# A change to a kernel

A Trainium2 kernel in Tile for eight cores. Each change is traced through the code before it is run; then its result is given, and at the end why.

## The inputs

From the reference program:

~~~python
kernel_name = 'mk_adj_preln_d1_adj_r2_481446'
_drawn_inputs = setup_float32
def setup_float32(seed: int=0):
    np.random.seed(seed)
    _w = jnp.asarray
    def _rec_inputs():
        import jax
        import jax.numpy as jnp
        _gk = jax.random.key(0)
        x = 7.22e-05 + 1 * jax.random.normal(jax.random.fold_in(_gk, 1), (64, 128, 1024), jnp.float32)
        _a = jax.random.bernoulli(jax.random.fold_in(_gk, 2), 0.125, (128, 128))
        _a = jnp.logical_or(_a, jnp.swapaxes(_a, -1, -2))
        _a = jnp.logical_or(_a, jnp.eye(128, dtype=bool))
        _af = _a.astype(jnp.float32)
        _af = _af * jax.random.uniform(jax.random.fold_in(_gk, 3), (128, 128), jnp.float32, 0.05, 0.27663)
        adj = _af
        return (x, adj)
    x, adj = _rec_inputs()
    def _L0_gnn_setup():
        import jax, jax.numpy as jnp
        import numpy as np
        N, B, T = (1024, 16, 128)
        key = jax.random.key(0)
        k1, k2, k3, k4 = jax.random.split(key, 4)
        x = jax.random.normal(k1, (B, T, N), dtype=jnp.float32)
        weight = jax.random.normal(k2, (T, T), dtype=jnp.float32) * (1.0 / np.sqrt(T))
        bias = jax.random.normal(k3, (T,), dtype=jnp.float32) * 0.01
        u = jax.random.uniform(k4, (N * N, 2), dtype=jnp.float32, minval=1e-06, maxval=1.0 - 1e-06)
        gumbel = -jnp.log(-jnp.log(u))
        return {'x': x, 'weight': weight, 'bias': bias, 'gumbel': gumbel}
    _L0_gnn_all = _L0_gnn_setup()
    _L0_gnn_in = {k: v for k, v in _L0_gnn_all.items() if k in ('bias', 'gumbel')}
    del _L0_gnn_all
    return {'x': x, 'adj': adj, 'L0_gnn_bias': _L0_gnn_in['bias'], 'L0_gnn_gumbel': _L0_gnn_in['gumbel']}
def setup_float32(seed=0):
    import zlib
    import numpy as np
    out = dict(_drawn_inputs(seed))
    spreads = {}
    factors = {'L0_gnn_bias': 8.0, 'L0_gnn_gumbel': 3.781}
    for name, (base, spread) in spreads.items():
        noise = np.random.default_rng([zlib.crc32(name.encode()), seed]).standard_normal(out[name].shape)
        drawn = base * np.exp(spread * noise) if base else spread * noise
        out[name] = jnp.asarray(drawn.astype(out[name].dtype))
    for name, factor in factors.items():
        out[name] = (out[name] * factor).astype(out[name].dtype)
    return out
def setup_inputs():
    return {k: jnp.asarray(v).astype(jnp.bfloat16) for k, v in setup_float32(0).items()}
~~~

## The kernel

This version passes the check below.

~~~python
from concourse import mybir
import concourse.bass as bass
from concourse.libnrt import ArmIdentity, get_dma_mask_from_physical
BF = mybir.dt.bfloat16
F32 = mybir.dt.float32
F16 = mybir.dt.float16
OP = mybir.AluOpType
ACT = mybir.ActivationFunctionType
ET = mybir.EngineType
GROUPS = [list(range(8))]
B, T, N, NB, NA = 8, 128, 1024, 8, 4
PACK = 2048.0
ROUND = 1.5 * 2.0 ** 34
def input_shard_spec():
    return {"x": (("core_a", "core_b", "hbm"), None, None)}
def _rank_map():
    table = {}
    for k in range(128):
        arm = ArmIdentity(k, n=128)
        table[arm.logical] = arm.pa
    return table
def kernel(tc, ins, outs):
    nc = tc.nc
    out = outs[0]
    x, wt, bias, gum = ins["x"], ins["adj"], ins["L0_gnn_bias"], ins["L0_gnn_gumbel"]
    phys = _rank_map()
    def pieces(b):
        n = (4, 4, 2, 2, 2, 1, 1, 1)[b]
        return [(i * N // n, (i + 1) * N // n) for i in range(n)]
    def n_sem(bs):
        return sum(len(pieces(b)) for b in bs)
    def links(rs):
        return sum(
            bin(get_dma_mask_from_physical(phys[r].phys, phys[0].phys)).count("1") for r in rs
        )
    ov = out[:, :, :].rearrange("(r b) t n -> b t r n", b=B)
    near_r, far_r, all_r = (1, 4), (4, 8), (1, 8)
    def own(b, lo, hi):
        nc.sync.dma_start(out=out[b][:, lo:hi], in_=xt[b][:, lo:hi])
    def others(oc, sem, slot, b, lo, hi, rr):
        src = slot[:, rr[0] - 1:rr[1] - 1, lo:hi]
        oc.wait_inc(sem, links(range(*rr)), acquire=[src])
        nc.sync.dma_start(out=ov[b][:, rr[0]:rr[1], lo:hi], in_=src)
    def ship(oc, bs, slot, sems, entry):
        for arm in tc.SwitchCoreId([ET.Pool], n=128):
            me = arm.logical % 8
            if me == 0:
                oc.wait_entry_barrier(synchronizes=entry)
                continue
            to = phys[arm.logical - me]
            mask = get_dma_mask_from_physical(arm.pa.phys, to.phys)
            for b in bs:
                for lo, hi in pieces(b):
                    oc.remote_dma(
                        slot(b)[:, me - 1, lo:hi], xt[b][:, lo:hi],
                        remote_sem=sems[b, lo][0 if me < 4 else 1],
                        pid=to.pnc, routing_id=to.rid, dma_engine_mask=mask,
                    )
    keep = tc.sbuf_pool(name="keep", bufs=1)
    keep_p = keep.__enter__()
    psum = tc.psum_pool(name="psum", bufs=4)
    psum_p = psum.__enter__()
    def bank(shape=(128, 512), dt=F32):
        return psum_p.tile(list(shape), dt, name="ps", tag="ps")
    def xbank():
        return psum_p.tile([128, 512], F32, name="px", tag="px")
    xt = [keep_p.tile([128, N], BF, name=f"x{b}") for b in range(B)]
    xw = keep_p.tile([128, NB, B, 128], BF, name="xw")
    wg = [keep_p.tile([128, 8, 256], BF, name=f"wg{q}") for q in range(4)]
    dvg = keep_p.tile([128, 8], F32, name="dvg")
    dbg = keep_p.tile([128, 8, 128], BF, name="dbg")
    bias_s = keep_p.tile([128, 1], BF, name="bias_s")
    bias_f = keep_p.tile([128, 1], F32, name="bias_f")
    wk = [keep_p.tile([128, 256], BF, name=f"wk{q}") for q in range(4)]
    ident = keep_p.tile([128, 128], BF, name="ident")
    ones_b = keep_p.tile([128, 128], BF, name="ones_b")
    recv_a = keep_p.tile([128, NA, 7, N], BF, name="recv_a")
    fin_pool = tc.sbuf_pool(name="fin", bufs=2)
    fin = fin_pool.__enter__()
    pro = tc.sbuf_pool(name="pro", bufs=1)
    pro_p = pro.__enter__()
    def sb(name, shape, dt=BF):
        return pro_p.tile(list(shape), dt, name=name)
    part = sb("part", [128, 8, 128])
    e1 = sb("e1", [128, 8, 128])
    xn_own = sb("xn_own", [128, 128])
    xn = sb("xn", [128, 8, 128])
    dp = sb("dp", [128, 8], F32)
    dvb = sb("dvb", [128, 8])
    dpg = sb("dpg", [128, 8, 8], F32)
    g_own = [sb(f"g_own{q}", [128, 128], F16) for q in range(4)]
    g = [sb(f"g{q}", [128, 8, 128], F16) for q in range(4)]
    w_s = sb("w_s", [128, 128])
    for b in range(B):
        nc.sync.dma_start(out=xt[b][:], in_=x[b])
    nc.sync.dma_start(out=w_s[:], in_=wt[:, :])
    eps_t = sb("eps_t", [128, 1], F32)
    tiny_t = sb("tiny_t", [128, 1], F32)
    warm = sb("warm", [128, 1], F32)
    nc.vector.memset(eps_t[:], 1e-5)
    nc.vector.memset(tiny_t[:], 1e-30)
    nc.scalar.activation(warm[:], eps_t[:], ACT.Abs_reciprocal_sqrt)
    nident = sb("nident", [128, 128])
    big = sb("big", [128, 128])
    unround_t = sb("unround_t", [128, 1], F32)
    nc.vector.memset(unround_t[:], -ROUND / PACK)
    nc.vector.memset(ones_b[:], 1.0)
    def eye(t, v):
        nc.gpsimd.memset(t, 0.0)
        nc.gpsimd.affine_select(
            out=t, in_=t, pattern=[[-1, 128]], compare_op=OP.not_equal,
            fill=v, base=0, channel_multiplier=1,
        )
    with tc.collective(
        replica_groups=GROUPS,
        shared_outs=[e1[:], xn[:], *[t[:] for t in g], *[w[:] for w in wg], dpg[:], recv_a[:]],
        sems=12 + 4 + n_sem(range(NA)),
    ) as cc:
      with tc.manual_schedule(engines={ET.PE, ET.Activation, ET.DVE, ET.Pool}):
        s = cc.sems
        pid = nc.partition_id()
        grow = sb("grow", [128, N, 2])
        gcol = sb("gcol", [128, NB, 128, 2])
        gv = gum[:, :].rearrange("(i j) c -> i (j c)", j=N)
        nc.sync.dma_start(
            out=grow[:].rearrange("p j c -> p (j c)"), in_=gv[bass.ds(pid * 128, 128), :]
        )
        nc.sync.dma_start(
            out=gcol[:].rearrange("p m j c -> p m (j c)"),
            in_=gv.rearrange("(m p) f -> p m f", p=128)[:, :, bass.ds(pid * 256, 256)],
        )
        nc.sync.dma_start(out=bias_s[:], in_=bias[:].rearrange("(p f) -> p f", f=1))
        eye(ident[:], 1.0)
        eye(nident[:], -1.0)
        eye(big[:], PACK)
        h = [sb(f"h{b}", [128, N]) for b in range(B)]
        wb = [sb(f"wb{b}", [128, 128]) for b in range(B)]
        diag = [sb(f"diag{b}", [128, 128]) for b in range(B)]
        spans = ((0, 224), (224, 512), (512, 736), (736, 1024))
        pavg = [bank((128, hi - lo)) for lo, hi in spans]
        negm = sb("negm", [128, B], F32)
        ssq = sb("ssq", [128, B], F32)
        rstd = sb("rstd", [128, B], F32)
        piv = sb("piv", [128, 2, 2], F32)
        stats = sb("stats", [128, 2, 6], F32)
        mv = sb("mv", [128, 2], F32)
        junk_v = sb("junk_v", [128, N])
        junk_a = sb("junk_a", [128, N])
        pend = []
        def xw_mm(b):
            for c in range(2):
                pxw = xbank()
                for mm in range(4):
                    m = c * 4 + mm
                    nc.tensor.matmul(
                        pxw[:, mm * 128:(mm + 1) * 128], h[b][:, m * 128:(m + 1) * 128], wb[b][:],
                        start=True, stop=True,
                    )
                pend.append((b, c, pxw))
        def xw_evac(n, eng=None):
            for _ in range(n):
                b, c, pxw = pend.pop(0)
                o, i = xw[:, c * 4:c * 4 + 4, b, :], pxw[:].rearrange("p (m o) -> p m o", m=4)
                if eng is nc.vector:
                    nc.vector.tensor_copy(o, i)
                else:
                    nc.scalar.copy(o, i)
        def col(t, b):
            return t[:, b:b + 1]
        def scaled(dst, src, b):
            nc.gpsimd.tensor_tensor(dst, src, col(rstd, b).to_broadcast([128, 128]), OP.mult)
        def total(b):
            nc.vector.tensor_scalar(
                junk_v[:], xt[b][:], -1.0 / N, 0.0, OP.mult, OP.add, accum_out=col(negm, b)
            )
        def square(b, shift):
            nc.scalar.activation(
                junk_a[:], xt[b][:], ACT.Square, bias=shift, accum_out=col(ssq, b)
            )
        def relu(b):
            nc.vector.tensor_scalar(h[b][:], xt[b][:], col(negm, b), 0.0, OP.add, OP.max)
        def root(s0, s1):
            nc.scalar.activation(
                rstd[:, s0:s1], ssq[:, s0:s1], ACT.Abs_reciprocal_sqrt, bias=eps_t[:], scale=1.0 / N
            )
        def avg_mm(b):
            for ps, (lo, hi) in zip(pavg, spans):
                nc.tensor.matmul(
                    ps[:], diag[b][:], h[b][:, lo:hi], start=(b == 1), stop=(b == 7)
                )
        d_row = sb("d_row", [128, N], F32)
        def keep_warm(n, src, ps):
            for _ in range(n):
                nc.tensor.matmul(ps[:], ident[:], src, start=True, stop=True)
        keep_warm(12, xt[0][:, 0:512], xbank())
        for b in range(2):
            nc.vector.tensor_scalar(piv[:, 0, b:b + 1], xt[b][:, 0:1], -1.0, None, OP.mult)
            square(b, piv[:, 0, b:b + 1])
            total(b)
            if b == 0:
                nc.gpsimd.tensor_scalar(h[0][:], xt[0][:], negm[:, 0:1], 0.0, OP.add, OP.max)
        nc.vector.tensor_tensor(piv[:, 1, :], piv[:, 0, :], negm[:, 0:2], OP.subtract)
        total(2)
        nc.vector.tensor_tensor(piv[:, 0, :], piv[:, 1, :], piv[:, 1, :], OP.mult)
        relu(1)
        nc.vector.scalar_tensor_tensor(
            ssq[:, 0:2], piv[:, 0, :], -float(N), ssq[:, 0:2], OP.mult, OP.add
        )
        nc.vector.tensor_scalar(ssq[:, 0:2], ssq[:, 0:2], 0.0, None, OP.max)
        total(3)
        square(2, col(negm, 2))
        root(0, 2)
        square(3, col(negm, 3))
        nc.vector.bn_stats(stats[:, 0, :], xt[4][:, 0:512])
        total(5)
        square(5, col(negm, 5))
        nc.vector.bn_stats(stats[:, 1, :], xt[4][:, 512:1024])
        total(6)
        root(2, 4)
        square(6, col(negm, 6))
        nc.vector.bn_aggr(mv[:], stats[:].rearrange("p k f -> p (k f)"))
        relu(2)
        nc.vector.tensor_scalar(col(ssq, 4), mv[:, 1:2], float(N), None, OP.mult)
        nc.vector.tensor_scalar(col(negm, 4), mv[:, 0:1], -1.0, None, OP.mult)
        total(7)
        root(4, 7)
        square(7, col(negm, 7))
        root(7, 8)
        relu(3)
        relu(4)
        relu(5)
        relu(6)
        relu(7)
        nc.vector.tensor_scalar(diag[7][:], ident[:], col(rstd, 7), None, OP.mult)
        for b in range(2):
            scaled(diag[b][:], ident[:], b)
        for b in range(2):
            scaled(wb[b][:], w_s[:], b)
        for b in range(2, 7):
            scaled(diag[b][:], ident[:], b)
        for b in range(2, 5):
            scaled(wb[b][:], w_s[:], b)
        for b in (1, 0):
            avg_mm(b)
        for b in range(2):
            xw_mm(b)
        for b in range(2, 8):
            avg_mm(b)
        pf = part[:].rearrange("p s f -> p (s f)")
        for i, (lo, hi) in enumerate(spans):
            (nc.scalar.copy if i % 2 else nc.vector.tensor_copy)(pf[:, lo:hi], pavg[i][:])
        inc = cc.remote_dma_broadcast_einops(
            e1[:], part[:], remote_sem=s[0], rearrange="R p S f -> S p R f"
        )
        cc.wait_inc(s[0], inc, acquire=[e1[:]])
        nc.gpsimd.tensor_tensor(d_row[:], grow[:, :, 1], grow[:, :, 0], OP.subtract)
        thr_row = sb("thr_row", [128, N], F32)
        pts = []
        for c in range(2):
            pt = bank()
            for mm in range(4):
                m = c * 4 + mm
                o = pt[:, mm * 128:(mm + 1) * 128]
                nc.tensor.matmul(o, gcol[:, m, :, 1], ident[:], start=True, stop=False)
                nc.tensor.matmul(o, gcol[:, m, :, 0], nident[:], start=False, stop=True)
            pts.append(pt)
        xw_evac(4)
        xw_mm(2)
        pa = bank([128, 128])
        for r in range(8):
            nc.tensor.matmul(pa[:], ident[:], e1[:, r, :], start=(r == 0), stop=(r == 7))
        sq = sb("sq", [128, 128])
        nrm = sb("nrm", [128, 128], F32)
        nc.scalar.activation(sq[:], pa[:], ACT.Square)
        pss = bank([128, 128])
        nc.tensor.matmul(pss[:], ones_b[:], sq[:], start=True, stop=True)
        nc.scalar.activation(nrm[:], pss[:], ACT.Abs_reciprocal_sqrt, bias=tiny_t[:])
        nc.vector.scalar_tensor_tensor(xn_own[:], nrm[:], 1.0 / 64e-12, pa[:], OP.min, OP.mult)
        inc = cc.remote_dma_broadcast_einops(
            xn[:], xn_own[:], remote_sem=s[1], repeat="R p f -> S p R f"
        )
        cc.wait_inc(s[1], inc, acquire=[xn[:]])
        nc.gpsimd.tensor_copy(bias_f[:], bias_s[:])
        for b in range(5, 8):
            scaled(wb[b][:], w_s[:], b)
        for c in range(2):
            nc.vector.tensor_tensor(
                thr_row[:, c * 512:(c + 1) * 512], d_row[:, c * 512:(c + 1) * 512], pts[c][:], OP.min
            )
        sl = thr_row[:, bass.ds(pid * 128, 128)]
        nc.vector.scalar_tensor_tensor(sl, ident[:], -1e30, sl, OP.mult, OP.add)
        xw_mm(3)
        xw_evac(2)
        xw_mm(4)
        xw_evac(4)
        nm_row = sb("nm_row", [128, N])
        adj = sb("adj", [128, N])
        nm_col = sb("nm_col", [128, NB, 128], F16)
        cnt = sb("cnt", [128, 6], F32)
        pcs = [bank() for _ in range(2)]
        pks = [bank() for _ in range(2)]
        pns = [xbank() for _ in range(2)]
        for c in range(2):
            nc.tensor.matmul(
                pcs[c][:], xn_own[:],
                xn[:, c * 4:c * 4 + 4, :].rearrange("p r f -> p (r f)"), start=True, stop=True,
            )
        keep_warm(1, h[2][:, 0:512], pks[0])
        for q in range(4):
            o = q % 2 * 256
            sl = slice(q * 256, q * 256 + 256)
            nc.vector.scalar_tensor_tensor(
                nm_row[:, sl], pcs[q // 2][:, o:o + 256], 1.0, thr_row[:, sl],
                OP.mult, OP.is_gt, accum_out=cnt[:, q:q + 1],
            )
        for q in range(4):
            pq = pks[q % 2][:, q // 2 * 128:q // 2 * 128 + 128]
            for c, w in enumerate((nident, big)):
                lo = (q * 2 + c) * 128
                nc.tensor.matmul(pq, w[:], nm_row[:, lo:lo + 128], start=(c == 0), stop=(c == 1))
            nc.scalar.copy(g_own[q][:], pq)
            inc = cc.remote_dma_broadcast_einops(
                g[q][:], g_own[q][:], remote_sem=s[2 + q], repeat="R p f -> S p R f"
            )
            cc.wait_inc(s[2 + q], inc, acquire=[g[q][:]])
            for m in (q * 2, q * 2 + 1):
                nc.tensor.matmul(
                    pns[q // 2][:, m % 4 * 128:m % 4 * 128 + 128],
                    nm_row[:, m * 128:m * 128 + 128], ident[:], start=True, stop=True,
                )
            if q == 2:
                nc.scalar.copy(
                    nm_col[:, 0:4, :], pns[0][:].rearrange("p (m f) -> p m f", m=4)
                )
        nc.scalar.copy(nm_col[:, 4:8, :], pns[1][:].rearrange("p (m f) -> p m f", m=4))
        xw_mm(5)
        xw_evac(2)
        nc.vector.tensor_reduce(cnt[:, 4:5], cnt[:, 0:4], mybir.AxisListType.X, OP.add)
        nc.vector.tensor_scalar(cnt[:, 5:6], cnt[:, 4:5], 1.0, -1e30, OP.is_le, OP.mult)
        for c in range(2):
            sl = slice(c * 512, c * 512 + 512)
            nc.vector.scalar_tensor_tensor(
                adj[:, sl], pcs[c][:], cnt[:, 5:6], d_row[:, sl], OP.add, OP.is_gt
            )
        sent = iter(s[7:12])
        def send_w(q, lo=0, hi=256):
            sem = next(sent)
            inc = cc.remote_dma_broadcast_einops(
                wg[q][:, :, lo:hi], wk[q][:, lo:hi], remote_sem=sem, repeat="R p f -> S p R f"
            )
            cc.wait_inc(sem, inc, acquire=[wg[q][:, :, lo:hi]])
        second = [sb(f"second{q}", [128, 128], F32) for q in range(4)]
        csq = [sb(f"csq{q}", [128, 256]) for q in range(4)]
        def weigh(q, lo, hi):
            nc.vector.tensor_tensor(
                wk[q][:, lo:hi], csq[q][:, lo:hi], adj[:, q * 256 + lo:q * 256 + hi], OP.mult
            )
        for q in range(4):
            pc = bank((128, 128))
            for r in range(8):
                nc.tensor.matmul(
                    pc[:], nm_col[:, r, :], g[q][:, r, :], start=(r == 0), stop=(r == 7)
                )
            first_m = sb(f"first{q}", [128, 128], F32)
            nc.vector.tensor_scalar(second[q][:], pc[:], PACK / 4, ROUND, OP.add, OP.add)
            if q in (1, 3):
                weigh(q - 1, 128, 256)
            nc.vector.scalar_tensor_tensor(
                first_m[:], second[q][:], ROUND, pc[:], OP.subtract, OP.subtract
            )
            if q in (1, 3):
                weigh(q - 1, 0, 128)
            if q == 1:
                send_w(0)
            if q == 2:
                weigh(1, 0, 256)
                send_w(1, 0, 128)
            nc.scalar.activation(
                csq[q][:, 128:256], second[q][:], ACT.Square, bias=unround_t[:], scale=1.0 / PACK
            )
            nc.scalar.activation(csq[q][:, 0:128], first_m[:], ACT.Square)
        weigh(3, 128, 256)
        weigh(3, 0, 128)
        xw_mm(6)
        xw_mm(7)
        pd = bank([128, 8])
        for k in range(NB):
            nc.tensor.matmul(
                pd[:, k:k + 1], wk[k // 2][:, (k % 2) * 128:(k % 2) * 128 + 128], ones_b[:, 0:1],
                start=True, stop=True,
            )
        nc.vector.tensor_copy(dp[:], pd[:])
        inc = cc.remote_dma_broadcast_einops(dpg[:], dp[:], remote_sem=s[6], repeat="R p f -> S p R f")
        cc.wait_inc(s[6], inc, acquire=[dpg[:]])
        send_w(1, 128, 256)
        for q in range(2, 4):
            send_w(q)
        keep_warm(4, nm_row[:, 0:512], bank())
        xw_evac(3)
        dd = sb("dd", [128, 4, 8], F32)
        nc.vector.tensor_reduce(
            dd[:, 0, :], dpg[:].rearrange("p r k -> p k r"), mybir.AxisListType.X, OP.add
        )
        nc.vector.tensor_scalar(dd[:, 1, :], dd[:, 0, :], 1.0, None, OP.max)
        nc.scalar.activation(dd[:, 2, :], dd[:, 1, :], ACT.Abs_reciprocal_sqrt)
        nc.vector.tensor_scalar(dd[:, 3, :], dd[:, 0, :], 1.0, None, OP.min)
        nc.vector.tensor_tensor(dvg[:], dd[:, 2, :], dd[:, 3, :], OP.mult)
        nc.vector.tensor_tensor(dvb[:], dd[:, 2, :], dd[:, 3, :], OP.mult)
        nc.gpsimd.tensor_tensor(
            xw[:, 7, 0], xw[:, 7, 0], dvg[:, 7:8].to_broadcast([128, 128]), OP.mult
        )
        for m in range(5):
            nc.vector.tensor_scalar(xw[:, m, 0], xw[:, m, 0], dvg[:, m:m + 1], None, OP.mult)
        for m in range(5, NB - 1):
            nc.scalar.activation(xw[:, m, 0], xw[:, m, 0], ACT.Copy, scale=dvg[:, m:m + 1])
        def part_mm(po, b, lo, hi, ms=range(8)):
            for q in range(lo // 256, hi // 256):
                for m in ms:
                    nc.tensor.matmul(
                        po[:, q * 256 - lo:q * 256 - lo + 256],
                        xw[:, m, b, :], wg[q][:, m, :],
                        start=(m == ms[0]), stop=(m == ms[-1]),
                    )
        def finish(po, b, lo, hi):
            tmp = fin.tile([128, 512], F32, name="tmp")
            nc.vector.tensor_tensor(
                tmp[:, 0:hi - lo], po[:, 0:hi - lo],
                dbg[:, lo // 128:hi // 128, :].rearrange("p r f -> p (r f)"), OP.mult,
            )
            xs = xt[b][:, lo:hi]
            nc.vector.scalar_tensor_tensor(xs, tmp[:, 0:hi - lo], bias_f[:], xs, OP.add, OP.add)
        def cuts(b):
            n = 256 if b < 2 else 512
            return [(lo, lo + n) for lo in range(0, N, n)]
        first = [(0, q * 256, q * 256 + 256) for q in range(4)]
        banks = {}
        dbb = [bank() for _ in range(2)]
        def spread(r0, r1):
            c = r0 // 4
            for r in range(r0, r1):
                nc.tensor.matmul(
                    dbb[c][:, (r - c * 4) * 128:(r - c * 4 + 1) * 128],
                    dvb[:, r:r + 1].to_broadcast([128, 128]), ident[:], start=True, stop=True,
                )
            o = (r0 - c * 4) * 128
            nc.scalar.copy(
                dbg[:, r0:r1, :].rearrange("p r f -> p (r f)"), dbb[c][:, o:o + (r1 - r0) * 128]
            )
        spread(0, 2)
        for i, p in enumerate(first):
            banks[p] = bank() if i < 2 else xbank()
            part_mm(banks[p], *p, ms=(0, 5, 1, 7, 2, 6, 3, 4) if i == 0 else range(8))
            finish(banks[p], *p)
            if i == 0:
                spread(2, 4)
                spread(4, 8)
                xw_evac(1)
        for b0, b1 in ((1, 2), (2, 4), (4, 8)):
            for m in range(NB):
                v = xw[:, m, b0:b1].rearrange("p b o -> p (b o)")
                nc.scalar.activation(v, v, ACT.Copy, scale=dvg[:, m:m + 1])
        for b in range(1, B):
            for i, (lo, hi) in enumerate(cuts(b)):
                po = bank() if i % 2 else xbank()
                part_mm(po, b, lo, hi)
                finish(po, b, lo, hi)
      it = iter(cc.sems[12:])
      sems = {
          (b, lo): [next(it), next(it)] if b == 0 else [next(it)] * 2
          for b in range(NA) for lo, _ in pieces(b)
      }
      ship(cc, range(NA), lambda b: recv_a[:, b], sems, [recv_a[:]])
      with tc.If(pid == 0):
          ps = pieces(0)
          own(0, *ps[0])
          for i, p in enumerate(ps):
              others(cc, sems[0, p[0]][0], recv_a[:, 0], 0, *p, near_r)
              if i < 3:
                  own(0, *ps[i + 1])
              others(cc, sems[0, p[0]][1], recv_a[:, 0], 0, *p, far_r)
          for b in range(1, NA):
              for lo, hi in pieces(b):
                  own(b, lo, hi)
                  others(cc, sems[b, lo][0], recv_a[:, b], b, lo, hi, all_r)
    pro.__exit__(None, None, None)
    rpool = tc.sbuf_pool(name="rpool", bufs=1)
    rp = rpool.__enter__()
    recv_b = rp.tile([128, B - NA, 7, N], BF, name="recv_b")
    rest = range(NA, B)
    with tc.collective(replica_groups=GROUPS, shared_outs=[recv_b[:]], sems=n_sem(rest), stream="out") as oc:
        it = iter(oc.sems)
        sems = {(b, lo): [next(it)] * 2 for b in rest for lo, _ in pieces(b)}
        ship(oc, rest, lambda b: recv_b[:, b - NA], sems, [recv_b[:]])
        with tc.If(pid == 0):
            for b in rest:
                for lo, hi in pieces(b):
                    own(b, lo, hi)
                    others(oc, sems[b, lo][0], recv_b[:, b - NA], b, lo, hi, all_r)
    rpool.__exit__(None, None, None)
    fin_pool.__exit__(None, None, None)
    psum.__exit__(None, None, None)
    keep.__exit__(None, None, None)
~~~

## The check

Each version is built for the chip and then run in the instruction-level simulator with its race detector on. The run must end, and the outputs must be finite and agree with the reference within bounds. A version can fail by a data race, a semaphore race, a deadlock, NaN or inf, wrong values, a read of memory that it has not written, or a refusal by the build. The simulator fills memory that was never written with NaN and refuses most reads of bytes that still belong to an earlier tile. Tile gives a tile its slot at its first write; tiles of one tag take their slots in the order in which the code first writes them, while other ready work may be reordered; a deadlock over slots is found when the kernel is built.

## Change 1, to the kernel above

~~~diff
--- before.py
+++ after.py
@@ -68,10 +68,10 @@
     xw = keep_p.tile([128, NB, B, 128], BF, name="xw")
     wg = [keep_p.tile([128, 8, 256], BF, name=f"wg{q}") for q in range(4)]
     dvg = keep_p.tile([128, 8], F32, name="dvg")
-    dbg = keep_p.tile([128, 8, 128], BF, name="dbg")
+    dbg = keep_p.tile([128, N], BF, name="dbg")
     bias_s = keep_p.tile([128, 1], BF, name="bias_s")
     bias_f = keep_p.tile([128, 1], F32, name="bias_f")
-    wk = [keep_p.tile([128, 256], BF, name=f"wk{q}") for q in range(4)]
+    wk = keep_p.tile([128, N], BF, name="wk")
     ident = keep_p.tile([128, 128], BF, name="ident")
     ones_b = keep_p.tile([128, 128], BF, name="ones_b")
     recv_a = keep_p.tile([128, NA, 7, N], BF, name="recv_a")
@@ -81,15 +81,16 @@
     pro_p = pro.__enter__()
     def sb(name, shape, dt=BF):
         return pro_p.tile(list(shape), dt, name=name)
-    part = sb("part", [128, 8, 128])
-    e1 = sb("e1", [128, 8, 128])
+    part = sb("part", [128, 2, 8, 64])
+    e1 = sb("e1", [128, 2, 8, 64])
     xn_own = sb("xn_own", [128, 128])
-    xn = sb("xn", [128, 8, 128])
+    xn = sb("xn", [128, 2, 8, 64])
     dp = sb("dp", [128, 8], F32)
     dvb = sb("dvb", [128, 8])
     dpg = sb("dpg", [128, 8, 8], F32)
-    g_own = [sb(f"g_own{q}", [128, 128], F16) for q in range(4)]
-    g = [sb(f"g{q}", [128, 8, 128], F16) for q in range(4)]
+    pack = ((0, 128), (256, 128), (512, 128), (768, 64), (896, 64))
+    g_own = [sb(f"g_own{lo}", [128, n], F16) for lo, n in pack]
+    g = [sb(f"g{lo}", [128, 8, n], F16) for lo, n in pack]
     w_s = sb("w_s", [128, 128])
     for b in range(B):
         nc.sync.dma_start(out=xt[b][:], in_=x[b])
@@ -114,7 +115,7 @@
     with tc.collective(
         replica_groups=GROUPS,
         shared_outs=[e1[:], xn[:], *[t[:] for t in g], *[w[:] for w in wg], dpg[:], recv_a[:]],
-        sems=12 + 4 + n_sem(range(NA)),
+        sems=15 + 4 + n_sem(range(NA)),
     ) as cc:
       with tc.manual_schedule(engines={ET.PE, ET.Activation, ET.DVE, ET.Pool}):
         s = cc.sems
@@ -122,13 +123,17 @@
         grow = sb("grow", [128, N, 2])
         gcol = sb("gcol", [128, NB, 128, 2])
         gv = gum[:, :].rearrange("(i j) c -> i (j c)", j=N)
-        nc.sync.dma_start(
-            out=grow[:].rearrange("p j c -> p (j c)"), in_=gv[bass.ds(pid * 128, 128), :]
-        )
-        nc.sync.dma_start(
-            out=gcol[:].rearrange("p m j c -> p m (j c)"),
-            in_=gv.rearrange("(m p) f -> p m f", p=128)[:, :, bass.ds(pid * 256, 256)],
-        )
+        gt = gv.rearrange("(m p) f -> p m f", p=128)
+        for i in range(2):
+            nc.sync.dma_start(
+                out=grow[i * 64:i * 64 + 64].rearrange("p j c -> p (j c)"),
+                in_=gv[i * 512:i * 512 + 512][bass.ds(pid * 64, 64), :],
+            )
+        for i in range(2):
+            nc.sync.dma_start(
+                out=gcol[:, :, i * 64:i * 64 + 64, :].rearrange("p m j c -> p m (j c)"),
+                in_=gt[:, :, i * 1024:i * 1024 + 1024][:, :, bass.ds(pid * 128, 128)],
+            )
         nc.sync.dma_start(out=bias_s[:], in_=bias[:].rearrange("(p f) -> p f", f=1))
         eye(ident[:], 1.0)
         eye(nident[:], -1.0)
@@ -136,7 +141,7 @@
         h = [sb(f"h{b}", [128, N]) for b in range(B)]
         wb = [sb(f"wb{b}", [128, 128]) for b in range(B)]
         diag = [sb(f"diag{b}", [128, 128]) for b in range(B)]
-        spans = ((0, 224), (224, 512), (512, 736), (736, 1024))
+        spans = ((0, 192), (192, 512), (512, 704), (704, 1024))
         pavg = [bank((128, hi - lo)) for lo, hi in spans]
         negm = sb("negm", [128, B], F32)
         ssq = sb("ssq", [128, B], F32)
@@ -147,13 +152,22 @@
         junk_v = sb("junk_v", [128, N])
         junk_a = sb("junk_a", [128, N])
         pend = []
+        def owned(t, r):
+            return t[:, r * 128:r * 128 + 128]
+        def natural(t, lo, hi):
+            v = t[:].rearrange("p (r h i) -> p h r i", r=8, h=2)
+            return v if hi - lo == N else v[:, lo // 512, lo % 512 // 64:(hi - 1) % 512 // 64 + 1, :]
+        def split(ap, n):
+            if n == N:
+                return ap.rearrange("p (h r i) -> p h r i", h=2, r=8)
+            return ap.rearrange("p (r i) -> p r i", i=64)
         def xw_mm(b):
             for c in range(2):
                 pxw = xbank()
                 for mm in range(4):
                     m = c * 4 + mm
                     nc.tensor.matmul(
-                        pxw[:, mm * 128:(mm + 1) * 128], h[b][:, m * 128:(m + 1) * 128], wb[b][:],
+                        pxw[:, mm * 128:(mm + 1) * 128], owned(h[b], m), wb[b][:],
                         start=True, stop=True,
                     )
                 pend.append((b, c, pxw))
@@ -178,7 +192,9 @@
                 junk_a[:], xt[b][:], ACT.Square, bias=shift, accum_out=col(ssq, b)
             )
         def relu(b):
-            nc.vector.tensor_scalar(h[b][:], xt[b][:], col(negm, b), 0.0, OP.add, OP.max)
+            nc.vector.tensor_scalar(
+                natural(h[b], 0, N), split(xt[b][:], N), col(negm, b), 0.0, OP.add, OP.max
+            )
         def root(s0, s1):
             nc.scalar.activation(
                 rstd[:, s0:s1], ssq[:, s0:s1], ACT.Abs_reciprocal_sqrt, bias=eps_t[:], scale=1.0 / N
@@ -186,7 +202,7 @@
         def avg_mm(b):
             for ps, (lo, hi) in zip(pavg, spans):
                 nc.tensor.matmul(
-                    ps[:], diag[b][:], h[b][:, lo:hi], start=(b == 1), stop=(b == 7)
+                    ps[:], diag[b][:], natural(h[b], lo, hi), start=(b == 1), stop=(b == 7)
                 )
         d_row = sb("d_row", [128, N], F32)
         def keep_warm(n, src, ps):
@@ -198,7 +214,9 @@
             square(b, piv[:, 0, b:b + 1])
             total(b)
             if b == 0:
-                nc.gpsimd.tensor_scalar(h[0][:], xt[0][:], negm[:, 0:1], 0.0, OP.add, OP.max)
+                nc.gpsimd.tensor_scalar(
+                    natural(h[0], 0, N), split(xt[0][:], N), negm[:, 0:1], 0.0, OP.add, OP.max
+                )
         nc.vector.tensor_tensor(piv[:, 1, :], piv[:, 0, :], negm[:, 0:2], OP.subtract)
         total(2)
         nc.vector.tensor_tensor(piv[:, 0, :], piv[:, 1, :], piv[:, 1, :], OP.mult)
@@ -246,14 +264,16 @@
             xw_mm(b)
         for b in range(2, 8):
             avg_mm(b)
-        pf = part[:].rearrange("p s f -> p (s f)")
+        pf = part[:].rearrange("p h s f -> p (h s f)")
         for i, (lo, hi) in enumerate(spans):
             (nc.scalar.copy if i % 2 else nc.vector.tensor_copy)(pf[:, lo:hi], pavg[i][:])
-        inc = cc.remote_dma_broadcast_einops(
-            e1[:], part[:], remote_sem=s[0], rearrange="R p S f -> S p R f"
-        )
-        cc.wait_inc(s[0], inc, acquire=[e1[:]])
-        nc.gpsimd.tensor_tensor(d_row[:], grow[:, :, 1], grow[:, :, 0], OP.subtract)
+            if i % 2:
+                c = i // 2
+                inc = cc.remote_dma_broadcast_einops(
+                    e1[:, c], part[:, c], remote_sem=s[c], rearrange="R p S f -> S p R f"
+                )
+                cc.wait_inc(s[c], inc, acquire=[e1[:, c]])
+        nc.vector.tensor_tensor(d_row[:], grow[:, :, 1], grow[:, :, 0], OP.subtract)
         thr_row = sb("thr_row", [128, N], F32)
         pts = []
         for c in range(2):
@@ -264,35 +284,38 @@
                 nc.tensor.matmul(o, gcol[:, m, :, 1], ident[:], start=True, stop=False)
                 nc.tensor.matmul(o, gcol[:, m, :, 0], nident[:], start=False, stop=True)
             pts.append(pt)
-        xw_evac(4)
-        xw_mm(2)
-        pa = bank([128, 128])
-        for r in range(8):
-            nc.tensor.matmul(pa[:], ident[:], e1[:, r, :], start=(r == 0), stop=(r == 7))
-        sq = sb("sq", [128, 128])
-        nrm = sb("nrm", [128, 128], F32)
-        nc.scalar.activation(sq[:], pa[:], ACT.Square)
-        pss = bank([128, 128])
-        nc.tensor.matmul(pss[:], ones_b[:], sq[:], start=True, stop=True)
-        nc.scalar.activation(nrm[:], pss[:], ACT.Abs_reciprocal_sqrt, bias=tiny_t[:])
-        nc.vector.scalar_tensor_tensor(xn_own[:], nrm[:], 1.0 / 64e-12, pa[:], OP.min, OP.mult)
-        inc = cc.remote_dma_broadcast_einops(
-            xn[:], xn_own[:], remote_sem=s[1], repeat="R p f -> S p R f"
-        )
-        cc.wait_inc(s[1], inc, acquire=[xn[:]])
+        xw_evac(2)
+        def threshold(c):
+            sl = slice(c * 512, c * 512 + 512)
+            nc.vector.tensor_tensor(thr_row[:, sl], d_row[:, sl], pts[c][:], OP.min)
+            ps = slice(c * 64, c * 64 + 64)
+            own = thr_row[ps, sl][:, bass.ds(pid * 64, 64)]
+            nc.vector.scalar_tensor_tensor(own, ident[ps, ps], -1e30, own, OP.mult, OP.add)
+        threshold(0)
+        sq = sb("sq", [128, 2, 64])
+        nrm = sb("nrm", [128, 2, 64], F32)
+        pas = [bank((128, 128)) for _ in range(2)]
+        for c in range(2):
+            pa, pss = pas[c][:, 0:64], pas[c][:, 64:128]
+            for r in range(8):
+                nc.tensor.matmul(pa, ident[:], e1[:, c, r, :], start=(r == 0), stop=(r == 7))
+            nc.scalar.activation(sq[:, c], pa, ACT.Square)
+            nc.tensor.matmul(pss, ones_b[:], sq[:, c], start=True, stop=True)
+            nc.scalar.activation(nrm[:, c], pss, ACT.Abs_reciprocal_sqrt, bias=tiny_t[:])
+            mine = xn_own[:, c * 64:c * 64 + 64]
+            nc.vector.scalar_tensor_tensor(mine, nrm[:, c], 1.0 / 64e-12, pa, OP.min, OP.mult)
+            inc = cc.remote_dma_broadcast_einops(
+                xn[:, c], mine, remote_sem=s[2 + c], repeat="R p f -> S p R f"
+            )
+            cc.wait_inc(s[2 + c], inc, acquire=[xn[:, c]])
+        threshold(1)
         nc.gpsimd.tensor_copy(bias_f[:], bias_s[:])
         for b in range(5, 8):
             scaled(wb[b][:], w_s[:], b)
-        for c in range(2):
-            nc.vector.tensor_tensor(
-                thr_row[:, c * 512:(c + 1) * 512], d_row[:, c * 512:(c + 1) * 512], pts[c][:], OP.min
-            )
-        sl = thr_row[:, bass.ds(pid * 128, 128)]
-        nc.vector.scalar_tensor_tensor(sl, ident[:], -1e30, sl, OP.mult, OP.add)
+        xw_mm(2)
+        xw_evac(2)
         xw_mm(3)
         xw_evac(2)
-        xw_mm(4)
-        xw_evac(4)
         nm_row = sb("nm_row", [128, N])
         adj = sb("adj", [128, N])
         nm_col = sb("nm_col", [128, NB, 128], F16)
@@ -300,40 +323,47 @@
         pcs = [bank() for _ in range(2)]
         pks = [bank() for _ in range(2)]
         pns = [xbank() for _ in range(2)]
-        for c in range(2):
+        def send_g(j):
+            lo, n = pack[j]
+            pq = pks[j % 2][:, j // 2 * 128:j // 2 * 128 + n]
+            for c, w in enumerate((nident, big)):
+                nc.tensor.matmul(
+                    pq, w[:], natural(nm_row, lo + c * n, lo + c * n + n), start=(c == 0), stop=(c == 1)
+                )
+            nc.scalar.copy(g_own[j][:], pq)
+            inc = cc.remote_dma_broadcast_einops(
+                g[j][:], g_own[j][:], remote_sem=s[4 + j], repeat="R p f -> S p R f"
+            )
+            cc.wait_inc(s[4 + j], inc, acquire=[g[j][:]])
+        def turn(c):
+            for r in range(4):
+                nc.tensor.matmul(
+                    pns[c][:, r * 128:r * 128 + 128], owned(nm_row, c * 4 + r), ident[:],
+                    start=True, stop=True,
+                )
+            o, i = nm_col[:, c * 4:c * 4 + 4, :], pns[c][:].rearrange("p (m f) -> p m f", m=4)
+            (nc.vector.tensor_copy if c else nc.scalar.copy)(o, i)
+        def cos_mm(c):
             nc.tensor.matmul(
-                pcs[c][:], xn_own[:],
-                xn[:, c * 4:c * 4 + 4, :].rearrange("p r f -> p (r f)"), start=True, stop=True,
-            )
-        keep_warm(1, h[2][:, 0:512], pks[0])
+                pcs[c][:], xn_own[:], xn[:, c].rearrange("p r f -> p (r f)"), start=True, stop=True
+            )
         for q in range(4):
             o = q % 2 * 256
             sl = slice(q * 256, q * 256 + 256)
+            if q == 0:
+                cos_mm(0)
             nc.vector.scalar_tensor_tensor(
-                nm_row[:, sl], pcs[q // 2][:, o:o + 256], 1.0, thr_row[:, sl],
+                natural(nm_row, q * 256, q * 256 + 256), split(pcs[q // 2][:, o:o + 256], 256), 1.0,
+                split(thr_row[:, sl], 256),
                 OP.mult, OP.is_gt, accum_out=cnt[:, q:q + 1],
             )
-        for q in range(4):
-            pq = pks[q % 2][:, q // 2 * 128:q // 2 * 128 + 128]
-            for c, w in enumerate((nident, big)):
-                lo = (q * 2 + c) * 128
-                nc.tensor.matmul(pq, w[:], nm_row[:, lo:lo + 128], start=(c == 0), stop=(c == 1))
-            nc.scalar.copy(g_own[q][:], pq)
-            inc = cc.remote_dma_broadcast_einops(
-                g[q][:], g_own[q][:], remote_sem=s[2 + q], repeat="R p f -> S p R f"
-            )
-            cc.wait_inc(s[2 + q], inc, acquire=[g[q][:]])
-            for m in (q * 2, q * 2 + 1):
-                nc.tensor.matmul(
-                    pns[q // 2][:, m % 4 * 128:m % 4 * 128 + 128],
-                    nm_row[:, m * 128:m * 128 + 128], ident[:], start=True, stop=True,
-                )
-            if q == 2:
-                nc.scalar.copy(
-                    nm_col[:, 0:4, :], pns[0][:].rearrange("p (m f) -> p m f", m=4)
-                )
-        nc.scalar.copy(nm_col[:, 4:8, :], pns[1][:].rearrange("p (m f) -> p m f", m=4))
-        xw_mm(5)
+            send_g(q)
+            if q == 0:
+                cos_mm(1)
+        turn(0)
+        turn(1)
+        send_g(4)
+        xw_mm(4)
         xw_evac(2)
         nc.vector.tensor_reduce(cnt[:, 4:5], cnt[:, 0:4], mybir.AxisListType.X, OP.add)
         nc.vector.tensor_scalar(cnt[:, 5:6], cnt[:, 4:5], 1.0, -1e30, OP.is_le, OP.mult)
@@ -342,67 +372,63 @@
             nc.vector.scalar_tensor_tensor(
                 adj[:, sl], pcs[c][:], cnt[:, 5:6], d_row[:, sl], OP.add, OP.is_gt
             )
-        sent = iter(s[7:12])
+        sent = iter(s[10:15])
         def send_w(q, lo=0, hi=256):
             sem = next(sent)
             inc = cc.remote_dma_broadcast_einops(
-                wg[q][:, :, lo:hi], wk[q][:, lo:hi], remote_sem=sem, repeat="R p f -> S p R f"
+                wg[q][:, :, lo:hi], wk[:, q * 256 + lo:q * 256 + hi], remote_sem=sem, repeat="R p f -> S p R f"
             )
             cc.wait_inc(sem, inc, acquire=[wg[q][:, :, lo:hi]])
-        second = [sb(f"second{q}", [128, 128], F32) for q in range(4)]
-        csq = [sb(f"csq{q}", [128, 256]) for q in range(4)]
-        def weigh(q, lo, hi):
-            nc.vector.tensor_tensor(
-                wk[q][:, lo:hi], csq[q][:, lo:hi], adj[:, q * 256 + lo:q * 256 + hi], OP.mult
-            )
-        for q in range(4):
-            pc = bank((128, 128))
+        csq = sb("csq", [128, N])
+        def weigh(lo, hi):
+            nc.vector.tensor_tensor(wk[:, lo:hi], csq[:, lo:hi], adj[:, lo:hi], OP.mult)
+        for j, (lo, n) in enumerate(pack):
+            pc = bank((128, 128))[:, 0:n]
             for r in range(8):
                 nc.tensor.matmul(
-                    pc[:], nm_col[:, r, :], g[q][:, r, :], start=(r == 0), stop=(r == 7)
-                )
-            first_m = sb(f"first{q}", [128, 128], F32)
-            nc.vector.tensor_scalar(second[q][:], pc[:], PACK / 4, ROUND, OP.add, OP.add)
-            if q in (1, 3):
-                weigh(q - 1, 128, 256)
+                    pc, nm_col[:, r, :], g[j][:, r, :], start=(r == 0), stop=(r == 7)
+                )
+            second, first_m = sb(f"second{j}", [128, n], F32), sb(f"first{j}", [128, n], F32)
+            plo, pn = pack[j - 1]
+            nc.vector.tensor_scalar(second[:], pc, PACK / 4, ROUND, OP.add, OP.add)
+            if j:
+                weigh(plo + pn, plo + 2 * pn)
             nc.vector.scalar_tensor_tensor(
-                first_m[:], second[q][:], ROUND, pc[:], OP.subtract, OP.subtract
-            )
-            if q in (1, 3):
-                weigh(q - 1, 0, 128)
-            if q == 1:
+                first_m[:], second[:], ROUND, pc, OP.subtract, OP.subtract
+            )
+            if j:
+                weigh(plo, plo + pn)
+            if j == 1:
                 send_w(0)
-            if q == 2:
-                weigh(1, 0, 256)
+            if j == 2:
                 send_w(1, 0, 128)
             nc.scalar.activation(
-                csq[q][:, 128:256], second[q][:], ACT.Square, bias=unround_t[:], scale=1.0 / PACK
-            )
-            nc.scalar.activation(csq[q][:, 0:128], first_m[:], ACT.Square)
-        weigh(3, 128, 256)
-        weigh(3, 0, 128)
+                csq[:, lo + n:lo + 2 * n], second[:], ACT.Square, bias=unround_t[:], scale=1.0 / PACK
+            )
+            nc.scalar.activation(csq[:, lo:lo + n], first_m[:], ACT.Square)
+        weigh(lo + n, lo + 2 * n)
+        weigh(lo, lo + n)
+        xw_mm(5)
         xw_mm(6)
-        xw_mm(7)
         pd = bank([128, 8])
-        for k in range(NB):
+        for k in range(2 * NB):
             nc.tensor.matmul(
-                pd[:, k:k + 1], wk[k // 2][:, (k % 2) * 128:(k % 2) * 128 + 128], ones_b[:, 0:1],
-                start=True, stop=True,
+                pd[k // 8 * 64:k // 8 * 64 + 64, k % 8:k % 8 + 1], wk[:, k * 64:k * 64 + 64],
+                ones_b[:, 0:1], start=True, stop=True,
             )
         nc.vector.tensor_copy(dp[:], pd[:])
-        inc = cc.remote_dma_broadcast_einops(dpg[:], dp[:], remote_sem=s[6], repeat="R p f -> S p R f")
-        cc.wait_inc(s[6], inc, acquire=[dpg[:]])
+        inc = cc.remote_dma_broadcast_einops(dpg[:], dp[:], remote_sem=s[9], repeat="R p f -> S p R f")
+        cc.wait_inc(s[9], inc, acquire=[dpg[:]])
         send_w(1, 128, 256)
         for q in range(2, 4):
             send_w(q)
         keep_warm(4, nm_row[:, 0:512], bank())
-        xw_evac(3)
+        xw_evac(1)
         dd = sb("dd", [128, 4, 8], F32)
         nc.vector.tensor_reduce(
             dd[:, 0, :], dpg[:].rearrange("p r k -> p k r"), mybir.AxisListType.X, OP.add
         )
-        nc.vector.tensor_scalar(dd[:, 1, :], dd[:, 0, :], 1.0, None, OP.max)
-        nc.scalar.activation(dd[:, 2, :], dd[:, 1, :], ACT.Abs_reciprocal_sqrt)
+        nc.scalar.activation(dd[:, 2, :], dd[:, 0, :], ACT.Abs_reciprocal_sqrt, bias=tiny_t[:])
         nc.vector.tensor_scalar(dd[:, 3, :], dd[:, 0, :], 1.0, None, OP.min)
         nc.vector.tensor_tensor(dvg[:], dd[:, 2, :], dd[:, 3, :], OP.mult)
         nc.vector.tensor_tensor(dvb[:], dd[:, 2, :], dd[:, 3, :], OP.mult)
@@ -425,7 +451,7 @@
             tmp = fin.tile([128, 512], F32, name="tmp")
             nc.vector.tensor_tensor(
                 tmp[:, 0:hi - lo], po[:, 0:hi - lo],
-                dbg[:, lo // 128:hi // 128, :].rearrange("p r f -> p (r f)"), OP.mult,
+                dbg[:, lo:hi], OP.mult,
             )
             xs = xt[b][:, lo:hi]
             nc.vector.scalar_tensor_tensor(xs, tmp[:, 0:hi - lo], bias_f[:], xs, OP.add, OP.add)
@@ -435,26 +461,25 @@
         first = [(0, q * 256, q * 256 + 256) for q in range(4)]
         banks = {}
         dbb = [bank() for _ in range(2)]
-        def spread(r0, r1):
-            c = r0 // 4
-            for r in range(r0, r1):
+        def spread(q):
+            c, r0 = q // 2, q % 2 * 4
+            for r in range(r0, r0 + 4):
                 nc.tensor.matmul(
-                    dbb[c][:, (r - c * 4) * 128:(r - c * 4 + 1) * 128],
-                    dvb[:, r:r + 1].to_broadcast([128, 128]), ident[:], start=True, stop=True,
-                )
-            o = (r0 - c * 4) * 128
-            nc.scalar.copy(
-                dbg[:, r0:r1, :].rearrange("p r f -> p (r f)"), dbb[c][:, o:o + (r1 - r0) * 128]
-            )
-        spread(0, 2)
+                    dbb[c][:, r * 64:r * 64 + 64], dvb[:, r:r + 1].to_broadcast([128, 128]),
+                    ident[:, c * 64:c * 64 + 64], start=True, stop=True,
+                )
+            nc.scalar.copy(dbg[:, q * 256:q * 256 + 256], dbb[c][:, r0 * 64:r0 * 64 + 256])
+        spread(0)
         for i, p in enumerate(first):
             banks[p] = bank() if i < 2 else xbank()
             part_mm(banks[p], *p, ms=(0, 5, 1, 7, 2, 6, 3, 4) if i == 0 else range(8))
             finish(banks[p], *p)
             if i == 0:
-                spread(2, 4)
-                spread(4, 8)
-                xw_evac(1)
+                for q in range(1, 4):
+                    spread(q)
+                xw_evac(3)
+                xw_mm(7)
+                xw_evac(2)
         for b0, b1 in ((1, 2), (2, 4), (4, 8)):
             for m in range(NB):
                 v = xw[:, m, b0:b1].rearrange("p b o -> p (b o)")
@@ -464,7 +489,7 @@
                 po = bank() if i % 2 else xbank()
                 part_mm(po, b, lo, hi)
                 finish(po, b, lo, hi)
-      it = iter(cc.sems[12:])
+      it = iter(cc.sems[15:])
       sems = {
           (b, lo): [next(it), next(it)] if b == 0 else [next(it)] * 2
           for b in range(NA) for lo, _ in pieces(b)
~~~

### Trace

1. Hunks in order.
   - `dbg` and `wk` become flat `[128, N]` tiles. `part`, `e1` and `xn` become `[128,2,8,64]`. `g_own` and `g` follow five `pack` entries.
   - `sems` goes from 12+4 to 15+4.
   - `grow` and `gcol` are loaded in halves. `spans` becomes (0,192), (192,512), (512,704), (704,1024).
   - `owned`, `natural` and `split` are added and used in `relu`, `avg_mm` and `xw_mm`.
   - `part` is sent in two halves on s[0] and s[1]. `d_row` moves to DVE.
   - The first `xw_evac(4)` becomes `xw_evac(2)`. `threshold` is added, and `xn` goes in halves on s[2] and s[3].
   - `xw_mm(2)` moves later. `xw_mm(4); xw_evac(4)` is removed after batch 3.
   - `send_g`, `turn` and `cos_mm` replace the old loops. `xw_mm(4)` replaces `xw_mm(5)` before the context `xw_evac(2)`.
   - `weigh` and the `pack` loop are rewritten. `xw_mm(5); xw_mm(6)` replace 6 and 7. `pd` has 16 matmuls, and dpg uses s[9].
   - `xw_evac(3)` becomes `xw_evac(1)`, and the `dd` root takes a bias.
   - `spread` is rewritten. The late `xw_evac(1)` becomes `xw_evac(3); xw_mm(7); xw_evac(2)`. The final semaphores start at 15.

2. Semaphores: e1 takes 0 and 1, xn takes 2 and 3, `s[4 + j]` for j=0..4 takes 4..8, dpg takes 9, and `iter(s[10:15])` supplies five. `send_w` is called as (0), (1,0,128), (1,128,256), (2), (3), which is five calls. `cc.sems[15:]` leaves 4 + n_sem. No semaphore is used twice.

3. Node order: do the columns agree? `natural(h, 0, 192)` gives half 0, r 0..2, because (191)%512//64+1 = 3. `natural(h, 704, 1024)` gives half 1, r 3..7. So `part` is ordered (h s f), and after the exchange a core owns 64 nodes at pid*64 and 64 at 512+pid*64. `grow` partitions 64..127 read rows 512+pid*64, and `gcol` second-half columns start at element 1024+pid*128, which is j = 512+pid*64. The orders agree.

4. `threshold(1)`: partitions 64..127, columns 512+pid*64, with `ident[64:128, 64:128]`. Both SBUF inputs start at partition 64, so they share a quadrant, which is what the Trainium skill's Vector engine page asks for. The diagonal falls on the core's own nodes.

5. `pa` and `pss` share one bank per c. Does `pss`'s start flag damage `pa`? The skill's PSUM page says the flag clears bits and not data, and `pa`'s group has already stopped, so `pa` stays readable for the later multiply.

6. `pd[64:128, ...]` for k=8..15 writes quadrants 2 and 3 with M=64. Each is a single start/stop matmul, so all of `pd` is written before `dp` copies it. The `dd` root takes bias 1e-30, and at a zero degree `dd[:,3]` = 0.

7. Tag `px` has `bufs=4`. Each `xw_mm` allocates two tiles and each `xw_evac(n)` frees n, first in first out. The initial `keep_warm` tile has no reader and frees itself. Running `pend`:
   - batches 0 and 1: 4; `xw_evac(2)`: 2
   - `xw_mm(2)`: 4; `xw_evac(2)`: 2
   - `xw_mm(3)`: 4; `xw_evac(2)`: 2, which is batch 3
   - `pns`: two more px tiles, freed by the copies in `turn(0)` and `turn(1)`
   - `xw_mm(4)`: 4; `xw_evac(2)`: 2, which is batch 4
   - `xw_mm(5)`: 4
   - `xw_mm(6)`: would be 6

8. Can `xw_mm(6)` find slots? The four live px tiles are (4,0), (4,1), (5,0), (5,1). The next release in code order is `xw_evac(1)` on ScalarE. It reads (4,0), written earlier on PE, and only `csq` activations from already traced `pc` products stand before it. So it can run and (6,0) gets its slot. Tile (6,1) needs a second release, and that is `xw_evac(3)` inside the `first` loop at i == 0.

9. What stands before `xw_evac(3)` on ScalarE? `manual_schedule` lists PE and Activation, so both keep code order. After `xw_evac(1)` comes `nc.scalar.activation(dd[:, 2, :], dd[:, 0, :], ...)`. It reads `dd[:,0]`, reduced from `dpg`; `dpg` comes from the broadcast of `dp`, copied from `pd`, and the `pd` matmuls follow `xw_mm(6)` on PE. So PE waits at (6,1) for ScalarE's `xw_evac(3)`, while ScalarE waits at the `dd` root for PE's `pd`. The cycle closes on every core.

10. Could the `pns` tiles or the other tag relieve it? `pns` were already counted as freed before batch 4 held its slots, and `ps` has its own four slots. All 8 PSUM banks are taken by the two tags. The old counts were 4, then 0 before batches 6 and 7, so `px` peaked at exactly four there.

11. Total of pieces: eight `xw_mm` calls give 16. The evacuations are 2+2+2+2+1+3+2 = 14; the old ones were 4+2+4+2+3+1 = 16. The last two left in `pend` are batch 7's, so `xw[:, :, 7, :]` is never written, yet the scaling loop for `(4, 8)` reads it. This second fault would be a read of unwritten memory if execution got that far.

12. Remaining places. `send_g(4)` uses `pks[0][:, 256:320]`, inside its bank. In `natural(nm_row, 768+c*64, ...)` each piece is one group of 64, and all four quarters of `nm_row` are written before it. `weigh` at j=3 covers 512..767 and at j=4 covers 768..895; the tail covers 896..1023 as (960,1024) and (896,960). `send_w(1, 0, 128)` at j=2 needs columns 256..383, written by that trip's `weigh`. Nothing faulty here.

13. Weighing: the slot cycle of steps 8 and 9 depends only on code order and on four px slots, so it holds on every schedule the manual order permits. The unwritten batch 7 lies behind it. The forecast is a deadlock over PSUM slots, found when the kernel is built.

Verdict before the run: it deadlocks (chance of passing: 3 in 100).

### Result

The version deadlocked.

~~~text
concourse.bass_interp.DeadlockException: Deadlock detected!
Tile px_614 (needed by I-615, InstMatmult from kernel.py::169) is waiting for a slot of tag 'px' (without tag= or offset=, a tile's tag is its name) of pool 'psum' (bufs=4); all of that tag's slots are held by px_498, px_599, px_604, px_609.
If the tiles on a line above must be live at the same time, raise bufs= for their tag or give some of them another tag.
Core 0, ins I-616, InstMatmult from kernel.py::169 deadlocked waiting for instruction I-615, InstMatmult from kernel.py::169 to start in instruction I-616
Core 0, ins I-617, InstMatmult from kernel.py::169 deadlocked waiting for instruction I-616, InstMatmult from kernel.py::169 to start in instruction I-617
Core 0, ins I-620, InstMatmult from kernel.py::415 deadlocked waiting for instruction I-618, InstMatmult from kernel.py::169 to start in instruction I-620
Core 0, ins I-621, InstMatmult from kernel.py::415 deadlocked waiting for instruction I-620, InstMatmult from kernel.py::415 to start in instruction I-621
Core 0, ins I-622, InstMatmult from kernel.py::415 deadlocked waiting for instruction I-620, InstMatmult from kernel.py::415 to start in instruction I-622
Core 0, ins I-622, InstMatmult from kernel.py::415 deadlocked waiting for instruction I-621, InstMatmult from kernels/tile_own_3
~~~

## Trying a fix

Steps 7 to 9 found it: `px_614` is (6,1), and holders `px_498`, `px_599`, `px_604`, `px_609` are (4,1), (5,0), (5,1), (6,0). Step 11 counts 14 evacuations for 16 tiles. Draining batches 2 and 3 before `pns` supplies both missing copies and cures both faults.

~~~diff
--- before.py
+++ after.py
@@ -316,5 +316,5 @@
         xw_evac(2)
         xw_mm(3)
-        xw_evac(2)
+        xw_evac(4)
         nm_row = sb("nm_row", [128, N])
         adj = sb("adj", [128, N])
~~~

After batch 3 `pend` is empty, batch 4 empties it again, and batches 5 and 6 fill exactly four `px` slots, so `pd` is reached. Evacuations of 1, 3 and 2 then drain batches 5, 6 and 7, sixteen in all, so `xw` is fully written. The two added copies need only earlier PE work. What remains is the risk of a race or a wrong value in the reordered exchanges, none of which showed on recounting. Chance of passing: 89 in 100.

The patched version passed the check.

The run confirms that the patched version builds and passes, which also bears out the sixteen evacuations; it was not run on a chip. The patch cures the fault for the check. It gives up one placement: batch 3's copies now stand before the `g_own` copies on ScalarE. By the code, an added `xw_evac(2)` before `xw_mm(5)` would also supply the two copies.

## Why change 1 failed

The rule that decides the case: under `manual_schedule`, PE and Activation keep code order, so when all of a tag's slots are held, the slot that a new tile needs must be released by work that does not wait on anything queued behind that new tile's producer. Here the release, `xw_evac(3)`, stood behind the `dd` root, which needs `pd` from behind `xw_mm(6)`.

Before the change, `xw_evac(4)` after batch 4 and `xw_evac(2)` after batch 5 left `pend` empty, so batches 6 and 7 exactly filled four slots.

On a chip. The build stops while the instructions are being ordered, so no program exists and nothing reaches a chip.

The trace in hindsight. The forecast was right. Steps 7 to 9 decided it, and the message bears out step 8: (6,0) did get a slot and (6,1) did not.

Step 11's second fault is real by count: 16 tiles made, 14 evacuated, batch 7 left. No run reached it.

To carry over. When a change moves tile producers and their evacuations on queues kept in code order, recount live tiles per tag at each producer, and check that the next evacuation does not wait on work queued behind that producer. Also check that the total evacuated equals the total produced.
